# A change to a kernel

A Trainium2 kernel in raw Bass. Each change is traced through the code before it is run; then its result is given, and at the end why.

## The inputs

From the reference program:

~~~python
kernel_name = 'mk_seq_preln_d1_jaxref_r4_0c29ff'
_drawn_inputs = setup_inputs
def setup_inputs(seed: int=0):
    np.random.seed(seed)
    _w = jnp.asarray
    def _L0_attn_setup():
        import jax, jax.numpy as jnp
        import numpy as np
        B, S, D = (2, 512, 512)
        H, HD = (16, 128)
        RD = 64
        ND = HD - RD
        KVR, QR = (128, 256)
        BASE = 10000.0
        NEG = -1e+30
        def _apply_rope(t):
            half = RD // 2
            seq = t.shape[2]
            inv_freq = 1.0 / BASE ** (jnp.arange(half, dtype=jnp.float32) / half)
            ang = jnp.arange(seq, dtype=jnp.float32)[:, None] * inv_freq
            cos, sin = (jnp.cos(ang), jnp.sin(ang))
            t1, t2 = (t[..., :half], t[..., half:])
            return jnp.concatenate([t1 * cos - t2 * sin, t1 * sin + t2 * cos], axis=-1)
        key = jax.random.key(seed)
        ks = jax.random.split(key, 9)
        def w(k, shape):
            return jax.random.normal(k, shape, jnp.float32) * shape[0] ** (-0.5)
        return {'x': jax.random.normal(ks[0], (B, S, D), jnp.float32), 'Wq_down': w(ks[1], (D, QR)), 'Wq_up': w(ks[2], (QR, H * ND)), 'Wq_rope': w(ks[3], (QR, H * RD)), 'Wkv_down': w(ks[4], (D, KVR)), 'Wk_up': w(ks[5], (KVR, H * ND)), 'Wk_rope': w(ks[6], (D, H * RD)), 'Wv_up': w(ks[7], (KVR, H * HD)), 'Wo': w(ks[8], (H * HD, D))}
    _L0_attn_in = _L0_attn_setup()
    def _L0_ffn_setup():
        import jax, jax.numpy as jnp
        import numpy as np
        D_MODEL = 512
        D_EXPERT = 2048
        EPS = 1e-08
        def ternary_quant(w):
            scale = jnp.mean(jnp.abs(w)) + EPS
            q = jnp.clip(jnp.round(w / scale), -1.0, 1.0) * scale
            return w + jax.lax.stop_gradient(q - w)
        key = jax.random.key(seed)
        k_x, k_up, k_gate, k_down = jax.random.split(key, 4)
        std_in = 1.0 / np.sqrt(D_MODEL)
        std_exp = 1.0 / np.sqrt(D_EXPERT)
        return {'x': jax.random.normal(k_x, (4, 512, D_MODEL), dtype=jnp.float32), 'W_up': jax.random.normal(k_up, (D_EXPERT, D_MODEL), dtype=jnp.float32) * std_in, 'W_gate': jax.random.normal(k_gate, (D_EXPERT, D_MODEL), dtype=jnp.float32) * std_in, 'W_down': jax.random.normal(k_down, (D_MODEL, D_EXPERT), dtype=jnp.float32) * std_exp}
    _L0_ffn_in = _L0_ffn_setup()
    _d = {'L0_attn_x': _L0_attn_in['x'], 'L0_attn_Wq_down': _L0_attn_in['Wq_down'], 'L0_attn_Wq_up': _L0_attn_in['Wq_up'], 'L0_attn_Wq_rope': _L0_attn_in['Wq_rope'], 'L0_attn_Wkv_down': _L0_attn_in['Wkv_down'], 'L0_attn_Wk_up': _L0_attn_in['Wk_up'], 'L0_attn_Wk_rope': _L0_attn_in['Wk_rope'], 'L0_attn_Wv_up': _L0_attn_in['Wv_up'], 'L0_attn_Wo': _L0_attn_in['Wo'], 'L0_ffn_W_up': _L0_ffn_in['W_up'], 'L0_ffn_W_gate': _L0_ffn_in['W_gate'], 'L0_ffn_W_down': _L0_ffn_in['W_down']}
    _x0 = _d['L0_attn_x']
    _d['L0_attn_x'] = jax.random.normal(jax.random.fold_in(jax.random.key(seed), 1), (1, 2048, 512), dtype=_x0.dtype)
    del _x0
    return _d
def setup_inputs(seed=0):
    import zlib
    import numpy as np
    out = dict(_drawn_inputs(seed))
    spreads = {}
    factors = {}
    for name, (base, spread) in spreads.items():
        noise = np.random.default_rng([zlib.crc32(name.encode()), seed]).standard_normal(out[name].shape)
        drawn = base * np.exp(spread * noise) if base else spread * noise
        out[name] = jnp.asarray(drawn.astype(out[name].dtype))
    for name, factor in factors.items():
        out[name] = (out[name] * factor).astype(out[name].dtype)
    return out
~~~

## The kernel

This version passes the check below. Parts that the changes do not touch are left out, as marked.

~~~python
from contextlib import ExitStack
import numpy as np
import concourse.bass as bass
from concourse import mybir
ALU = mybir.AluOpType
ACT = mybir.ActivationFunctionType
AX_X = mybir.AxisListType.X
F32 = mybir.dt.float32
F32R = mybir.dt.float32r
BF16 = mybir.dt.bfloat16
P = 128
LN_EPS = 1e-5
# ... lines 13 to 15 left out
T, D = 2048, 512
H, HD, RD = 16, 128, 64
# ... lines 18 to 24 left out
CH = 512
NC = T // CH
TC = CH // P
PAIRS = H // 2
# ... lines 29 to 34 left out
def load_pair_weights(sp, hbm, pair_w, pair, loaded):
    cols = bass.ds(pair * P, P)
    for name, s0, k in (("Wq_rope", ROT_Q, KQ), ("Wk_rope", ROT_K, KD), ("Wq_up", PLAIN_Q, KQ), ("Wk_up", PLAIN_K, 1)):
        sp.dma_start(pair_w["raw"][:, s0:s0 + k, :],
                     hbm[name].rearrange("(k p) n -> p k n", p=P)[:, :, cols]).then_inc(loaded, 16)
def pair_views(pair_w, j):
    raw, (hi, lo) = pair_w["raw"], pair_w["split"][j]
# ... lines 42 to 47 left out
def latents(nc, hbm, keep, pair_w, xT, qlatT, kvT):
# ... lines 49 to 53 left out
    with ExitStack() as ctx:
        def sb(name, shape, dt=F32):
            return ctx.enter_context(nc.sbuf_tensor(name, shape, dt))
        def sem(name):
            return ctx.enter_context(nc.semaphore(name))
        x = sb("x", [P, NT, D])
        w_raw = sb("wlat_raw", [P, KD, QR + KVR])
        w = [sb(f"wlat_{n}", [P, KD, QR + KVR], F32R) for n in ("hi", "lo")]
# ... lines 62 to 67 left out
        x_loaded = [sem(f"x_loaded{i}") for i in range(NC)]
# ... lines 69 to 89 left out
        def lat(dst, m, c):
            cols = slice(c * CH, (c + 1) * CH)
# ... lines 92 to 96 left out
        def _(sp):
            for c in range(NC):
                rows = slice(TC * c, TC * (c + 1))
                sp.dma_start(x[:, rows, :], hbm["x"].rearrange("(t p) d -> p t d", p=P)[:, rows, :]
                             ).then_inc(x_loaded[c], 16)
                if c == 0:
                    sp.dma_start(w_raw[:, :, 0:QR],
                                 hbm["Wq_down"].rearrange("(k p) n -> p k n", p=P)).then_inc(wlat_loaded, 16)
                    sp.dma_start(w_raw[:, :, QR:QR + KVR],
                                 hbm["Wkv_down"].rearrange("(k p) n -> p k n", p=P)).then_inc(wlat_loaded, 16)
                    sp.dma_start(ident[:], hbm["ident"]).then_inc(ident_loaded, 16)
            load_pair_weights(sp, hbm, pair_w, 0, pair_loaded)
        @block.vector
        def _(dve):
# ... lines 111 to 114 left out
            def chunk_stats(c):
# ... lines 116 to 119 left out
                rows = slice(TC * c, TC * (c + 1))
                nc.vector.tensor_scalar(std[:, rows], mv[:, rows, 1], LN_EPS, None, ALU.add).then_inc(var_ready, 1)
                dve.wait_ge(std_ready, c + 1)
                nc.vector.reciprocal(rstd[:, rows], std[:, rows]).then_inc(rstd_ready if c else rstd_done, 1)
            for c in range(AHEAD):
# ... lines 125 to 127 left out
                if c == 0:
                    dve.wait_ge(rstd_done, 1)
                    for t in range(TC):
                        nc.vector.tensor_scalar(x[:, t, :], x[:, t, :], mv[:, t, 0:1], rstd[:, t:t + 1],
                                                ALU.subtract, ALU.mult).then_inc(xn_ready, 1)
            for c in range(NC + 2):
                for i in range(TC):
                    if c < NC:
                        t = TC * c + i
                        dve.wait_ge(xt_hi_ready, t + 1)
                        nc.vector.tensor_tensor(xT[1][:, :, t * P:(t + 1) * P],
                                                ps[:, t % 2, :].rearrange("p (k n) -> p k n", k=KD),
                                                xT[0][:, :, t * P:(t + 1) * P].bitcast(F32),
                                                ALU.subtract).then_inc(xt_lo_ready, 1)
                    if 1 <= c <= NC and i < NL:
                        dve.wait_ge(lat_hi_ready, NL * (c - 1) + i + 1)
                        nc.vector.scalar_tensor_tensor(lat(1, i, c - 1), ps[:, LAT0 + i, :], lat_scale(i),
                                                       lat(0, i, c - 1).bitcast(F32), ALU.mult,
                                                       ALU.subtract).then_inc(lat_lo_ready, 1)
# ... lines 147 to 156 left out
        def _(pool):
            pool.wait_ge(wlat_hi_ready, 1)
            nc.gpsimd.tensor_tensor(w[1][:], w_raw[:], w[0][:].bitcast(F32), ALU.subtract).then_inc(wlat_lo_ready, 1)
            for c in range(1, NC):
                pool.wait_ge(rstd_ready, c)
                for t in range(TC * c, TC * (c + 1)):
                    nc.gpsimd.tensor_scalar(x[:, t, :], x[:, t, :], mv[:, t, 0:1], rstd[:, t:t + 1],
                                            ALU.subtract, ALU.mult).then_inc(xn_ready, 1)
# ... lines 165 to 168 left out
        def _(act):
            def root(c):
                rows = slice(TC * c, TC * (c + 1))
                act.wait_ge(var_ready, c + 1)
                nc.scalar.activation(std[:, rows], std[:, rows], ACT.Sqrt).then_inc(std_ready, 1)
            for c in range(AHEAD):
                root(c)
                if c == 0:
                    act.wait_ge(wlat_loaded, 32)
                    nc.scalar.copy(w[0][:], w_raw[:]).then_inc(wlat_hi_ready, 1)
# ... lines 179 to 201 left out
        def _(pe):
# ... lines 203 to 239 left out
def heads_inputs(nc, hbm, keep, pair_w, xT, qlatT, kvT):
# ... lines 241 to 245 left out
    with ExitStack() as ctx:
        def sb(name, shape, dt=F32):
            return ctx.enter_context(nc.sbuf_tensor(name, shape, dt))
        def sem(name):
            return ctx.enter_context(nc.semaphore(name))
# ... lines 251 to 253 left out
        wvT = [sb(f"wvT_{n}", [P, 2, P], F32R) for n in ("hi", "lo")]
        wo_raw = sb("wo_raw", [P, 2, D])
        wo = [sb(f"wo_{n}", [P, 2, D], F32R) for n in ("hi", "lo")]
        wvo_out = sb("wvo_out", [P, 2, D])
        by_cos = sb("by_cos", [P, 2, CH])
        by_sin = sb("by_sin", [P, 2, CH])
        rot_out = sb("rot_out", [P, 2, CH])
        plain_out = sb("plain_out", [P, 2, CH])
        ps = ctx.enter_context(nc.psum_tensor("ps_proj", [P, 8, CH], F32))
        tables_loaded = sem("tables_loaded")
        w_loaded = sem("w_loaded")
        w_hi_ready = sem("w_hi_ready")
        w_lo_ready = sem("w_lo_ready")
        wo_hi_ready = sem("wo_hi_ready")
        wv_landed = sem("wv_landed")
        wv_turned = sem("wv_turned")
        wv_hi_ready = sem("wv_hi_ready")
# ... lines 271 to 277 stand in the diff
        multiplied = sem("multiplied")
# ... lines 279 to 290 stand in the diff
            heads = bass.ds(pair * 2, 2)
            load_pair_weights(sp, hbm, pair_w, pair, w_loaded)
            sp.dma_start(wv_raw[:], hbm["Wv_up"].rearrange("p (h n) -> p h n", n=P)[:, heads, :]
                         ).then_inc(w_loaded, 16)
            sp.dma_start(wo_raw[:], hbm["Wo"].rearrange("(h p) n -> p h n", p=P)[:, heads, :]
                         ).then_inc(w_loaded, 16)
        def split_hi(j):
            for raw, hi, _lo in pair_views(pair_w, j):
                last = nc.scalar.copy(hi, raw)
            last.then_inc(w_hi_ready, 1)
        def split_lo(j):
            for raw, hi, lo in pair_views(pair_w, j):
                last = nc.gpsimd.tensor_tensor(lo, raw, hi.bitcast(F32), ALU.subtract)
            last.then_inc(w_lo_ready, 1)
        block = ctx.enter_context(nc.Block())
        @block.sync
        def _(sp):
            sp.dma_start(cos[:], hbm["cos"]).then_inc(tables_loaded, 16)
            sp.dma_start(sin[:], hbm["sin"]).then_inc(tables_loaded, 16)
            with sp.Fori(0, PAIRS // 2) as i:
                for j in range(2):
                    pair = 2 * i + j
                    following = sp.snap((pair + 1) % PAIRS)
                    for c in range(NC):
                        toks = slice(c * CH, (c + 1) * CH)
                        for g in range(2):
                            sp.wait_ge(rot_done, PER_PAIR * j + 2 * c + g + 1)
                            sp.dma_start(hbm["rotT"][ROT[g][0], bass.ds(pair, 1), :, toks],
                                         rot_out[:, g, :]).then_inc(rot_stored[g], 16)
                        for g in range(2):
                            sp.wait_ge(plain_done, PER_PAIR * j + 2 * c + g + 1)
                            sp.dma_start(hbm["plainT"][PLAIN[g][0], bass.ds(pair, 1), :, toks],
                                         plain_out[:, g, :]).then_inc(plain_stored[g], 16)
# ... lines 324 to 326 left out
                    sp.dma_start(hbm["wvo"].rearrange("(h p) n -> p h n", p=P)[:, bass.ds(2 * following, 2), :],
                                 wvo_out[:]).then_inc(wvo_stored, 16)
# ... lines 329 to 332 left out
        def _(act):
            for s in (*plain_stored, wvo_stored):
                act.sem_inc(s, 16)
            with act.Fori(0, PAIRS // 2) as i:
                for j in range(2):
                    for c in range(NC):
                        if c == NC - 1:
                            act.wait_ge(wv_turned, j + 1)
                            nc.scalar.copy(wvT[0][:], ps[:, WV_BANK, 0:2 * P].rearrange("p (h n) -> p h n", h=2)
                                           ).then_inc(wv_hi_ready, 1)
                        for g in range(2):
                            act.wait_ge(plain_ready, PER_PAIR * j + 2 * c + g + 1)
                            act.wait_ge(plain_stored[g], 16)
                            act.sem_inc(plain_stored[g], -16)
                            nc.scalar.copy(plain_out[:, g, :], ps[:, PLAIN0 + g, :]).then_inc(plain_taken, 1)
# ... lines 348 to 350 left out
                        if c == 1:
                            act.wait_ge(w_loaded, 16 * NW * (j + 1))
                            act.sem_inc(wv_landed, 1)
                            split_hi(1 - j)
                            nc.scalar.copy(wo[0][:], wo_raw[:]).then_inc(wo_hi_ready, 1)
                    act.wait_ge(wvo_ready, j + 1)
                    act.wait_ge(wvo_stored, 16)
                    act.sem_inc(wvo_stored, -16)
                    nc.scalar.copy(wvo_out[:], ps[:, WVO0:WVO0 + 2, :]).then_inc(wvo_copied, 1)
                act.sem_inc(plain_ready, -2 * PER_PAIR)
                act.sem_inc(plain_taken, -2 * PER_PAIR)
# ... lines 362 to 369 stand in the diff
                pool.sem_inc(s, 16)
            with pool.Fori(0, PAIRS // 2) as i:
                for j in range(2):
                    for c in range(NC):
                        for g in range(2):
                            pool.wait_ge(multiplied, PER_PAIR * j + 2 * c + g + 1)
                            pool.wait_ge(rot_stored[g], 16)
                            pool.sem_inc(rot_stored[g], -16)
# ... lines 378 to 381 left out
                            pool.sem_inc(rot_done, 1)
                        if c == 1:
                            pool.wait_ge(w_hi_ready, j + 1)
                            split_lo(1 - j)
# ... lines 386 to 393 stand in the diff
            dve.sem_inc(products_free, 2)
            half = P // 2
            with dve.Fori(0, PAIRS // 2) as i:
                for j in range(2):
                    for c in range(NC):
                        toks = slice(c * CH, (c + 1) * CH)
                        if c == NC - 1:
                            dve.wait_ge(wv_hi_ready, j + 1)
                            nc.vector.tensor_tensor(wvT[1][:],
                                                    ps[:, WV_BANK, 0:2 * P].rearrange("p (h n) -> p h n", h=2),
                                                    wvT[0][:].bitcast(F32), ALU.subtract).then_inc(wv_lo_ready, 1)
# ... lines 405 to 424 left out
        def _(pe):
# ... lines 426 to 468 left out
QCH = 256
TPU = QCH // P
UPH = T // QCH
UNITS = 2 * UPH
# ... lines 473 to 478 stand in the diff
def attention_plan():
    steps = [(u, s) for u in range(UNITS) for s in range(u % UPH + 1)]
    first = [steps.index((u, 0)) for u in range(UNITS)]
    in_turn = {}
    for u in range(UNITS):
        n = u % UPH + 1
# ... lines 485 to 488 left out
    def soften(softmax, count):
        nonlocal softened
        for _ in range(min(count, len(softmax))):
            plan.append(softmax.pop(0))
            softened += 1
    for g in range(TPU * UNITS + 5):
        todo = in_turn.get(g, [])
        score, softmax, out = [], [], []
        if g < TPU * UNITS:
            u, t = divmod(g, TPU)
            score = [("scores", u, t, p) for p in range(len(pieces(u % UPH)))]
        if 0 < g <= TPU * UNITS:
            u, t = divmod(g - 1, TPU)
            softmax = [("exp", u, t, p) for p in range(len(pieces(u % UPH)))]
        if g >= 5:
            out = [("out", *divmod(g - 5, TPU))]
        at = []
        for p in range(len(score)):
            leaves = max(scored + p - RING + 1 - softened, 0)
            at.append(min(max(at[-1] + 1 if at else 0, leaves + 1 if leaves else 0), len(todo)))
        def score_next(k):
            nonlocal scored
            while score and at[0] <= k:
                soften(softmax, scored - RING + 1 - softened)
                plan.append(score.pop(0))
                at.pop(0)
                scored += 1
        if todo and todo[0] in first:
            score_next(0)
            plan.append(("turn", todo[0], *steps[todo[0]]))
            at = [max(x - 1, 0) for x in at]
        for k, n in enumerate(todo + [None]):
# ... lines 521 to 526 left out
            if n is not None:
                plan.append(("values", n, *steps[n]))
            if out:
                plan.append(out.pop(0))
            if n is not None and (n + 1 == len(steps) or n + 1 in first):
# ... lines 532 to 538 stand in the diff
def attention(nc, hbm, keep):
    y, kv, ident = keep["y"], keep["kv"], keep["ident"]
    plan = attention_plan()
    tile_pieces = [(u, t, p) for u in range(UNITS) for t in range(TPU) for p in range(len(pieces(u % UPH)))]
    NPIECES = len(tile_pieces)
    NSTEPS = sum(e[0] == "values" for e in plan)
    piece_no = {x: n for n, x in enumerate(tile_pieces)}
    with ExitStack() as ctx:
        def sb(name, shape, dt=F32):
            return ctx.enter_context(nc.sbuf_tensor(name, shape, dt))
        def sem(name):
            return ctx.enter_context(nc.semaphore(name))
        k_raw, q_raw, w_raw = sb("k_raw", [P, T]), sb("q_raw", [P, T]), sb("wvo_raw", [P, D])
        k = [[sb(f"k_{n}{j}", [P, T], F32R) for n in ("hi", "lo")] for j in range(2)]
        q = [[sb(f"q_{n}{j}", [P, T], F32R) for n in ("hi", "lo")] for j in range(2)]
        w = [[sb(f"wvo_{n}{j}", [P, D], F32R) for n in ("hi", "lo")] for j in range(2)]
        probs = sb("probs", [P, 2, TPU, T])
        turned = [sb(f"turned_{n}", [P, 2, 2, QCH], F32R) for n in ("hi", "lo")]
        o = [sb(f"o_{n}", [P, 2, QCH], F32R) for n in ("hi", "lo")]
        negmax = sb("negmax", [P, 2, RING])
        bias = sb("bias", [P, 2, TPU])
        sums = sb("sums", [P, 4, TPU, RING])
        total = sb("total", [P, 2, TPU])
        share = sb("share", [P, 2, TPU])
        mask_raw = sb("mask_raw", [P, TPU, QCH])
        mask = sb("mask", [P, TPU, QCH], BF16)
        identb = sb("identb", [P, P], BF16)
# ... lines 566 to 577 stand in the diff
        scores_ready = sem("scores_ready")
        max_done = sem("max_done")
        bias_ready = sem("bias_ready")
        exp_done = sem("exp_done")
# ... lines 582 to 593 left out
        def load_qk(sp, pair, head, n, toks, done):
            pr, raw = bass.ds(pair, 1), (q_raw, k_raw)[n]
            sp.dma_start(raw[0:ND, toks], hbm["plainT"][n, pr, ND * head:ND * (head + 1), toks]).then_inc(done, 16)
            for f in range(2):
                r = P // 2 * f + HALF * head
                sp.dma_start(raw[ND + HALF * f:ND + HALF * (f + 1), toks],
                             hbm["rotT"][n, pr, r:r + HALF, toks]).then_inc(done, 16)
        def load_wvo(sp, pair, head, done):
# ... lines 602 to 619 stand in the diff
        def split_lo(pool, j, n, before):
            pool.wait_ge(split_hi_ready, before + n + 1)
            raw, hi, lo = split_views(j, n)
            nc.gpsimd.tensor_tensor(lo, raw, hi.bitcast(F32), ALU.subtract).then_inc(split_ready, 1)
        block = ctx.enter_context(nc.Block())
        @block.sync
        def _(sp):
# ... lines 627 to 639 stand in the diff
                    load_head(sp, i if j == 0 else sp.snap((i + 1) % PAIRS), 1 - j)
# ... lines 641 to 654 stand in the diff
                    for n in range(SPLITS):
                        split_lo(pool, 1 - j, n, SPLITS * j)
                    pool.drain().then_inc(raw_free, 1)
# ... lines 658 to 666 stand in the diff
                        j, n = args
                        split_hi(act, 1 - j, n, j)
                    if kind == "exp":
                        u, t, p = args
                        n = piece_no[u, t, p]
                        first_key, keys = pieces(u % UPH)[p]
                        act.wait_ge(bias_ready, TPU * u + t + 1)
# ... lines 674 to 677 left out
                    if kind == "turn":
                        n, u, s = args
                        act.wait_ge(turn_ready, n + 1)
                        nc.scalar.copy(turned[0][:, n % 2], ps_turn[:, n % 2]).then_inc(turned_hi_ready, 1)
                    if kind == "sums":
                        u, = args
                        act.wait_ge(o_ready, u + 1)
                        nc.scalar.copy(o[0][:, u % 2, :], ps_o[:, u % 2, 0:QCH]).then_inc(o_hi_ready, 1)
                act.sem_inc(k_loaded, -96)
                act.sem_inc(q_loaded, -96)
                act.sem_inc(w_loaded, -32)
                act.sem_inc(bias_ready, -TPU * UNITS)
                act.sem_inc(turn_ready, -NSTEPS)
# ... lines 691 to 697 stand in the diff
                    if kind == "scores":
                        u, t, p = args
                        tile = pieces(u % UPH)
                        n = piece_no[u, t, p]
# ... lines 702 to 711 left out
                    if kind == "turn":
# ... lines 713 to 715 left out
                        nc.vector.tensor_tensor(turned[1][:, n % 2], ps_turn[:, n % 2],
                                                turned[0][:, n % 2].bitcast(F32),
                                                ALU.subtract).then_inc(turned_lo_ready, 1)
                    if kind == "sums":
                        u, = args
                        dve.wait_ge(o_hi_ready, u + 1)
                        nc.vector.tensor_tensor(o[1][:, u % 2, :], ps_o[:, u % 2, 0:QCH],
                                                o[0][:, u % 2, :].bitcast(F32), ALU.subtract).then_inc(o_lo_ready, 1)
                    if kind == "out":
                        u, t = args
                        dve.wait_ge(out_ready, TPU * u + t + 1)
                        if t == 0:
                            nc.vector.tensor_reduce(total[:, u % 2, :], sums[:, u % 4, :, 0:len(pieces(u % UPH))],
                                                    AX_X, ALU.add).then_inc(share_done, 1)
                            dve.wait_ge(share_done, 2 * u + 1)
# ... lines 731 to 736 stand in the diff
                dve.sem_inc(max_done, -maxima)
                dve.sem_inc(turned_hi_ready, -NSTEPS)
                dve.sem_inc(o_hi_ready, -UNITS)
                dve.sem_inc(out_ready, -TPU * UNITS)
                dve.sem_inc(share_done, -2 * UNITS)
        @block.tensor
# ... lines 743 to 748 stand in the diff
                for kind, *args in plan:
                    if kind == "scores":
                        u, t, p = args
                        j, c = divmod(u, UPH)
                        n = piece_no[u, t, p]
# ... lines 754 to 760 stand in the diff
                            last = nc.tensor.matmul(ps_scores[:, n % RING, 0:keys], q[j][x][:, row * P:(row + 1) * P],
                                                    k[j][z][:, first_key:first_key + keys],
                                                    start=(m == 0), stop=(m == 2 and not diagonal))
                        if diagonal:
# ... lines 765 to 767 left out
                    if kind == "turn":
                        n, u, s = args
                        if s == 0:
                            pe.wait_ge(exp_done, RING + piece_no[u, TPU - 1, len(pieces(u % UPH)) - 1] + 1)
                        pe.wait_ge(turned_lo_ready, n + 1)
                        for kb in range(2):
                            for t in range(TPU):
# ... lines 775 to 778 left out
                    if kind == "values":
                        n, u, s = args
                        if s == 0:
                            pe.wait_ge(out_added, 1 + max(TPU * (u - 1), 0))
                        products = [(x, z, kb) for x, z in ((0, 0), (1, 0), (0, 1)) for kb in range(2)]
                        for m, (x, z, kb) in enumerate(products):
# ... lines 785 to 788 left out
                            last = nc.tensor.matmul(ps_o[:, u % 2, 0:QCH], kv[x][:, 2 * s + kb, :],
                                                    turned[z][:, n % 2, kb, :],
                                                    start=(s == 0 and m == 0),
                                                    stop=(s == u % UPH and m == len(products) - 1))
                        if s == u % UPH:
                            last.then_inc(o_ready, 1)
# ... lines 795 to 801 stand in the diff
                        for m, (x, z) in enumerate(parts(0, 1)):
                            last = nc.tensor.matmul(ps_o[:, u % 2, :], o[x][:, u % 2, t * P:(t + 1) * P], w[u // UPH][z][:],
                                                    start=(m == 0), stop=(m == 2))
                        last.then_inc(out_ready, 1)
                pe.sem_inc(split_ready, -2 * SPLITS)
# ... lines 807 to 810 left out
                pe.sem_inc(out_added, -TPU * UNITS)
ET = E // P
QUARTERS = 4
def ternary_weights(nc, hbm, keep, ffn):
    y, ident = keep["y"], keep["ident"]
    wT, scale, mv, rstd = ffn["wT"], ffn["scale"], ffn["mv"], ffn["rstd"]
    QW = D * E // P // QUARTERS
    sources = (hbm["W_up"].rearrange("(r p) n -> p r n", p=P),
               hbm["W_gate"].rearrange("(r p) n -> p r n", p=P),
               hbm["W_down"].rearrange("(r p) n -> p r n", p=P))
    with ExitStack() as ctx:
        def sb(name, shape, dt=F32):
            return ctx.enter_context(nc.sbuf_tensor(name, shape, dt))
        def sem(name):
            return ctx.enter_context(nc.semaphore(name))
        raw = [sb(f"ternary_raw{m}", [P, QUARTERS, QW]) for m in range(2)]
# ... lines 827 to 836 left out
        loaded = [[sem(f"ternary_loaded{b}{q}") for q in range(QUARTERS)] for b in range(2)]
# ... lines 838 to 853 left out
        def _(sp):
            for m in range(3):
                for q in range(QUARTERS):
# ... lines 857 to 859 left out
                    sp.dma_start(raw[m % 2][:, q, :].rearrange("p (r n) -> p r n", r=n),
                                 sources[m][:, n * q:n * (q + 1), :]).then_inc(loaded[m % 2][q], 16)
        @block.gpsimd
        def _(pool):
            nc.gpsimd.memset(ones[:], 1.0).then_inc(ones_ready, 1)
        @block.scalar
        def _(act):
            nc.scalar.copy(identb[:], ident[:]).then_inc(identb_ready, 1)
            act.wait_ge(var_ready, 1)
            nc.scalar.activation(std[:], std[:], ACT.Sqrt).then_inc(std_ready, 1)
            def abs_sum(m, q):
                act.wait_ge(loaded[m % 2][q], 16 * (m // 2 + 1))
# ... lines 872 to 877 left out
            for m in range(3):
                for q in range(QUARTERS):
                    if m < 2:
                        abs_sum(m + 1, q)
                    for b in range(4):
# ... lines 883 to 889 left out
                        nc.scalar.copy(put, turned).then_inc(signs_copied, 1)
# ... lines 891 to 894 left out
        def _(dve):
# ... lines 896 to 903 left out
            for m in range(3):
# ... lines 905 to 915 left out
                for q in range(QUARTERS):
# ... lines 917 to 923 left out
                    nc.vector.scalar_tensor_tensor(signs[:, n % 2, :], raw[m % 2][:, q, :], bound[:, m, 0:1], below,
                                                   ALU.is_gt, ALU.subtract).then_inc(signs_ready, 1)
        @block.tensor
        def _(pe):
            pe.wait_ge(ones_ready, 1)
            pe.wait_ge(identb_ready, 1)
            for m in range(3):
# ... lines 931 to 933 left out
                for q in range(QUARTERS):
                    n = QUARTERS * m + q
                    pe.wait_ge(signs_ready, n + 1)
                    for b in range(4):
                        if n:
                            pe.wait_ge(signs_copied, 4 * (n - 1) + b + 1)
                        for r in range(4):
                            at = (r * D + b * P) if m < 2 else (4 * b + r) * P
# ... lines 942 to 944 left out
def feed_forward(nc, hbm, keep, ffn, out):
# ... lines 946 to 949 left out
    with ExitStack() as ctx:
        def sb(name, shape, dt=F32):
            return ctx.enter_context(nc.sbuf_tensor(name, shape, dt))
        def sem(name):
            return ctx.enter_context(nc.semaphore(name))
        xn = sb("xn3", [P, 2, D])
        hT = [sb(f"hT_{n}", [P, 2, KD, CH], F32R) for n in ("hi", "lo")]
        gated = sb("gated", [P, CH])
        hidden = sb("hidden", [P, CH])
        hid = [sb(f"hidden_{n}", [P, 2, CH], F32R) for n in ("hi", "lo")]
# ... lines 960 to 984 left out
        def _(dve):
            def normalise(chunk, t):
                row = bass.ds(chunk * TC + t, 1)
                nc.vector.tensor_scalar(xn[:, t % 2, :], y[:, row, :], mv[:, row, 0], rstd[:, row],
                                        ALU.subtract, ALU.mult).then_inc(xn_ready, 1)
            def h_low(slot, t, count):
                dve.wait_ge(h_hi_ready, count)
                nc.vector.tensor_tensor(h_tile(1, slot, t), turned(), h_tile(0, slot, t).bitcast(F32),
                                        ALU.subtract).then_inc(h_lo_ready, 1)
# ... lines 994 to 999 left out
            with dve.Fori(0, NC) as i:
                following, slot = dve.snap((i + 1) % NC), dve.snap((i + 1) % 2)
                for e in range(ET):
# ... lines 1003 to 1009 left out
                    nc.vector.tensor_tensor(hid[1][:, e % 2, :], hidden[:], hid[0][:, e % 2, :].bitcast(F32),
                                            ALU.subtract).then_inc(hid_lo_ready, 1)
# ... lines 1012 to 1028 left out
        def _(sp):
# ... lines 1030 to 1037 left out
        def _(act):
            def h_high(slot, t, count):
                act.wait_ge(turn_ready, count)
                nc.scalar.copy(h_tile(0, slot, t), turned()).then_inc(h_hi_ready, 1)
# ... lines 1042 to 1044 left out
            with act.Fori(0, NC) as i:
                slot = act.snap((i + 1) % 2)
                for e in range(ET):
# ... lines 1048 to 1051 left out
                    nc.scalar.copy(hid[0][:, e % 2, :], hidden[:]).then_inc(hid_hi_ready, 1)
# ... lines 1053 to 1058 left out
        def _(pe):
# ... lines 1060 to 1104 left out
def program(nc, hbm, out):
    hbm["plainT"] = nc.dram_tensor("plainT", [2, PAIRS, P, T], F32, kind="Internal").ap()
    hbm["rotT"] = nc.dram_tensor("rotT", [2, PAIRS, P, T], F32, kind="Internal").ap()
    hbm["wvo"] = nc.dram_tensor("wvo", [H * P, D], F32, kind="Internal").ap()
    def sb(owner, name, shape, dt=F32):
        return owner.enter_context(nc.sbuf_tensor(name, shape, dt))
    def two(owner, name, shape):
        return [sb(owner, f"{name}_{n}", shape, F32R) for n in ("hi", "lo")]
    with ExitStack() as ctx:
        keep = {"ident": sb(ctx, "ident", [P, P])}
        place = nc.sbuf_base
        keep["y"] = sb(ctx, "y", [P, NT, D])
        qlatT = [nc.alloc_sbuf_tensor_at(f"qlatT_{n}", [P, KQ, T], F32R, offset=place + i * KQ * T * 4)
# ... lines 1118 to 1123 stand in the diff
                          "split": [two(c2, f"pair{j}", [P, NSL, P]) for j in range(2)]}
                latents(nc, hbm, keep, pair_w, xT, qlatT, kvT)
                heads_inputs(nc, hbm, keep, pair_w, xT, qlatT, kvT)
            attention(nc, hbm, keep)
# ... lines 1128 to 1130 left out
        ternary_weights(nc, hbm, keep, ffn)
        feed_forward(nc, hbm, keep, ffn, out)
def constants():
# ... lines 1134 to 1138 left out
    query = np.arange(QCH).reshape(TPU, P).T[:, :, None]
# ... lines 1140 to 1142 left out
def kernel(**inputs):
# ... lines 1144 to 1151 left out
    hbm = {n: nc.dram_tensor(f"in_{n}", a.shape, mybir.dt.from_np(a.dtype), kind="ExternalInput").ap()
# ... lines 1153 to 1157 left out
~~~

## The check

Each version is built for the chip and then run in the instruction-level simulator with its race detector on. The run must end, and the outputs must be finite and agree with the reference within bounds. A version can fail by a data race, a semaphore race, a deadlock, NaN or inf, wrong values, a read of memory that it has not written, or a refusal by the build. The simulator fills memory that was never written with NaN and refuses most reads of bytes that still belong to an earlier tile.

## Change 1, to the kernel above

~~~diff
--- before.py
+++ after.py
@@ -271,7 +271,7 @@
         wv_lo_ready = sem("wv_lo_ready")
         wvo_ready = sem("wvo_ready")
         wvo_copied = sem("wvo_copied")
-        wvo_stored = sem("wvo_stored")
+        rot_stored, plain_stored, wvo_stored = (keep[f"{n}_stored"] for n in ("rot", "plain", "wvo"))
         rot_ready = sem("rot_ready")
         rot_bank_free = sem("rot_bank_free")
         rot_taken = sem("rot_taken")
@@ -279,12 +279,10 @@
         rot_summed = sem("rot_summed")
         products_free = sem("products_free")
         rot_done = sem("rot_done")
-        rot_stored = [sem(f"rot_stored{i}") for i in range(2)]
         plain_ready = sem("plain_ready")
         plain_bank_free = sem("plain_bank_free")
         plain_taken = sem("plain_taken")
         plain_done = sem("plain_done")
-        plain_stored = [sem(f"plain_stored{i}") for i in range(2)]
         NW = PAIR_LOADS + 2
         PER_PAIR = 2 * NC
         def load_weights(sp, pair):
@@ -362,8 +360,6 @@
                 act.sem_inc(w_loaded, -2 * 16 * NW)
                 act.sem_inc(wv_turned, -2)
                 act.sem_inc(wvo_ready, -2)
-            for s in (*plain_stored, wvo_stored):
-                act.wait_ge(s, 16)
         @block.gpsimd
         def _(pool):
             for s in rot_stored:
@@ -386,8 +382,6 @@
                 pool.sem_inc(multiplied, -2 * PER_PAIR)
                 pool.sem_inc(rot_summed, -2 * PER_PAIR)
                 pool.sem_inc(w_hi_ready, -2)
-            for s in rot_stored:
-                pool.wait_ge(s, 16)
         @block.vector
         def _(dve):
             dve.wait_ge(tables_loaded, 32)
@@ -473,6 +467,7 @@
 PIECE = CH
 RING = 4
 SPLITS = 2 * NC + 1
+FIRST = 3
 def pieces(c):
     keys = (c + 1) * QCH
     return [(k, min(PIECE, keys - k)) for k in range(0, keys, PIECE)]
@@ -532,7 +527,7 @@
                 plan.append(("sums", steps[n][0]))
         soften(softmax, len(softmax))
         j, c = divmod(g // TPU, UPH)
-        k = TPU * (c - 2) + g % TPU
+        k = TPU * (c - 3) + g % TPU
         if j < 2 and 0 <= k < SPLITS:
             plan.append(("split", j, k))
     return plan
@@ -566,12 +561,13 @@
         ps_scores = ctx.enter_context(nc.psum_tensor("ps_scores", [P, RING, PIECE], F32))
         ps_turn = ctx.enter_context(nc.psum_tensor("ps_turn", [P, 2, 2, QCH], F32))
         ps_o = ctx.enter_context(nc.psum_tensor("ps_o", [P, 2, D], F32))
-        y_loaded = sem("y_loaded")
+        y_loaded = [sem(f"y_loaded{m}") for m in range(NC)]
         mask_loaded = sem("mask_loaded")
         mask_ready = sem("mask_ready")
         k_loaded, q_loaded, w_loaded = sem("k_loaded"), sem("q_loaded"), sem("wvo_loaded")
-        first_loaded = [sem(f"first_loaded{i}") for i in range(3)]
-        first_hi_done = sem("first_hi_done")
+        first_loaded = [sem(f"first_loaded{i}") for i in range(2)]
+        first_hi_ready, first_lo_ready = sem("first_hi_ready"), sem("first_lo_ready")
+        first_split = sem("first_split")
         raw_free = sem("raw_free")
         split_hi_ready = sem("split_hi_ready")
         split_ready = sem("split_ready")
@@ -602,18 +598,18 @@
             sp.dma_start(w_raw[:], hbm["wvo"].rearrange("(q h p) n -> q h p n", h=2, p=P)[bass.ds(pair, 1), head, :, :]
                          ).then_inc(done, 16)
         def load_head(sp, pair, head):
+            load_wvo(sp, pair, head, w_loaded)
             load_qk(sp, pair, head, 1, slice(0, T), k_loaded)
             load_qk(sp, pair, head, 0, slice(0, T), q_loaded)
-            load_wvo(sp, pair, head, w_loaded)
         def split_views(j, n):
-            if n == 2 * NC:
+            if n == 0:
                 return w_raw[:], w[j][0][:], w[j][1][:]
-            raw, (hi, lo) = (q_raw, q[j]) if n % 2 else (k_raw, k[j])
-            cols = slice(n // 2 * CH, (n // 2 + 1) * CH)
+            raw, (hi, lo) = (k_raw, k[j]) if n % 2 else (q_raw, q[j])
+            cols = slice((n - 1) // 2 * CH, ((n - 1) // 2 + 1) * CH)
             return raw[:, cols], hi[:, cols], lo[:, cols]
         def split_hi(act, j, n, heads_before):
-            if n in (0, 1, 2 * NC):
-                loaded, loads = {0: (k_loaded, 3), 1: (q_loaded, 3), 2 * NC: (w_loaded, 1)}[n]
+            if n < 3:
+                loaded, loads = ((w_loaded, 1), (k_loaded, 3), (q_loaded, 3))[n]
                 act.wait_ge(loaded, 16 * loads * (heads_before + 1))
             raw, hi, _ = split_views(j, n)
             nc.scalar.copy(hi, raw).then_inc(split_hi_ready, 1)
@@ -627,13 +623,16 @@
             for n in (1, 0):
                 load_qk(sp, 0, 0, n, slice(0, CH), first_loaded[0])
             sp.dma_start(mask_raw[:], hbm["mask"]).then_inc(mask_loaded, 16)
+            for s in (*keep["rot_stored"], *keep["plain_stored"], keep["wvo_stored"]):
+                sp.wait_ge(s, 16)
+            load_wvo(sp, 0, 0, first_loaded[0])
             for n in (1, 0):
                 load_qk(sp, 0, 0, n, slice(CH, T), first_loaded[1])
-            load_wvo(sp, 0, 0, first_loaded[2])
-            for m in range(4):
-                sp.dma_start(y[:, 4 * m:4 * m + 4, :],
-                             hbm["x"].rearrange("(t p) d -> p t d", p=P)[:, 4 * m:4 * m + 4, :]
-                             ).then_inc(y_loaded, 16)
+            for m in range(NC):
+                rows = slice(TC * m, TC * (m + 1))
+                sp.dma_start(y[:, rows, :], hbm["x"].rearrange("(t p) d -> p t d", p=P)[:, rows, :]
+                             ).then_inc(y_loaded[m], 16)
+            sp.wait_ge(first_split, 1)
             with sp.Fori(0, PAIRS) as i:
                 for j in range(2):
                     sp.wait_ge(raw_free, j + 1)
@@ -641,14 +640,9 @@
                 sp.sem_inc(raw_free, -2)
         @block.gpsimd
         def _(pool):
-            for n in range(SPLITS):
-                for at, part, loads in ((0, 0, 6), (2, 1, 6), (2 * NC, 2, 1)):
-                    if n == at:
-                        pool.wait_ge(first_loaded[part], 16 * loads)
-                raw, hi, lo = split_views(0, n)
-                nc.gpsimd.tensor_copy(hi, raw).then_inc(first_hi_done, 1)
-                pool.wait_ge(first_hi_done, n + 1)
-                nc.gpsimd.tensor_tensor(lo, raw, hi.bitcast(F32), ALU.subtract).then_inc(split_ready, 1)
+            for n in range(FIRST, SPLITS):
+                split_lo(pool, 0, n, -FIRST)
+            pool.sem_inc(split_hi_ready, FIRST - SPLITS)
             pool.drain().then_inc(raw_free, 1)
             with pool.Fori(0, PAIRS) as i:
                 for j in range(2):
@@ -658,9 +652,17 @@
                 pool.sem_inc(split_hi_ready, -2 * SPLITS)
         @block.scalar
         def _(act):
+            act.wait_ge(first_loaded[0], 16 * 7)
+            for n in range(FIRST):
+                raw, hi, _ = split_views(0, n)
+                nc.scalar.copy(hi, raw).then_inc(first_hi_ready, 1)
             act.wait_ge(mask_loaded, 16)
             nc.scalar.copy(mask[:], mask_raw[:])
             nc.scalar.copy(identb[:], ident[:]).then_inc(mask_ready, 1)
+            act.wait_ge(first_loaded[1], 16 * 6)
+            for n in range(FIRST, SPLITS):
+                raw, hi, _ = split_views(0, n)
+                nc.scalar.copy(hi, raw).then_inc(split_hi_ready, 1)
             with act.Fori(0, PAIRS) as i:
                 for kind, *args in plan:
                     if kind == "split":
@@ -691,7 +693,10 @@
                 act.sem_inc(o_ready, -UNITS)
         @block.vector
         def _(dve):
-            dve.wait_ge(y_loaded, 64)
+            for n in range(FIRST):
+                dve.wait_ge(first_hi_ready, n + 1)
+                raw, hi, lo = split_views(0, n)
+                nc.vector.tensor_tensor(lo, raw, hi.bitcast(F32), ALU.subtract).then_inc(first_lo_ready, 1)
             with dve.Fori(0, PAIRS) as i:
                 maxima = 0
                 for kind, *args in plan:
@@ -731,6 +736,8 @@
                             nc.vector.reciprocal(share[:, u % 2, :], total[:, u % 2, :]).then_inc(share_done, 1)
                             dve.wait_ge(share_done, 2 * u + 2)
                         row = TPU * (u % UPH) + t
+                        if u < UPH and row % TC == 0:
+                            dve.wait_ge(y_loaded[row // TC], 16)
                         nc.vector.scalar_tensor_tensor(y[:, row, :], ps_o[:, u % 2, :], share[:, u % 2, t:t + 1], y[:, row, :],
                                                        ALU.mult, ALU.add).then_inc(out_added, 1)
                 dve.sem_inc(scores_ready, -NPIECES)
@@ -743,6 +750,9 @@
         def _(pe):
             pe.wait_ge(mask_ready, 1)
             pe.sem_inc(exp_done, RING)
+            pe.wait_ge(first_lo_ready, FIRST)
+            pe.sem_inc(split_ready, FIRST)
+            pe.sem_inc(first_split, 1)
             pe.sem_inc(turned_lo_ready, 2)
             pe.sem_inc(out_added, 1)
             with pe.Fori(0, PAIRS) as i:
@@ -754,7 +764,7 @@
                         first_key, keys = pieces(c)[p]
                         row = TPU * c + t
                         if c % 2 == 0 and (t, p) == (0, 0):
-                            pe.wait_ge(split_ready, SPLITS * j + c + 2)
+                            pe.wait_ge(split_ready, SPLITS * j + FIRST + c)
                         pe.wait_ge(exp_done, n + 1)
                         diagonal = first_key + keys == (c + 1) * QCH
                         for m, (x, z) in enumerate(parts(0, 1)):
@@ -795,7 +805,7 @@
                     if kind == "out":
                         u, t = args
                         if t == 0 and u % UPH == 0:
-                            pe.wait_ge(split_ready, SPLITS * (u // UPH + 1))
+                            pe.wait_ge(split_ready, SPLITS * (u // UPH) + 1)
                         if t == 0:
                             pe.wait_ge(o_lo_ready, u + 1)
                         pe.wait_ge(out_added, TPU * u + t + 1)
@@ -1118,6 +1128,9 @@
                  for i, n in enumerate(("hi", "lo"))]
         with ExitStack() as c1:
             keep["kv"] = two(c1, "kv", [P, NT, KVR])
+            for n in ("rot", "plain"):
+                keep[f"{n}_stored"] = [c1.enter_context(nc.semaphore(f"{n}_stored{g}")) for g in range(2)]
+            keep["wvo_stored"] = c1.enter_context(nc.semaphore("wvo_stored"))
             with ExitStack() as c2:
                 xT, kvT = two(c2, "xT", [P, KD, T]), two(c2, "kvT", [P, T])
                 pair_w = {"raw": sb(c2, "pair_raw", [P, NSL, P]),
~~~

### Trace

1. The diff in order.
- `heads_inputs`: `rot_stored`, `plain_stored` and `wvo_stored` come from `keep`. The closing waits at 16 on ACT and on Pool are gone.
- Plan: `FIRST = 3`; split index `TPU * (c - 3) + g % TPU`.
- `attention` semaphores: four `y_loaded`, two `first_loaded`, and new `first_hi_ready`, `first_lo_ready`, `first_split`.
- `load_head`, `split_views`, `split_hi`: w becomes index 0, then k and q chunks.
- SP: two chunk loads and the mask, then waits on the five store semaphores, then the other loads, then `first_split`.
- Pool: the first head's lo for n = 3..8. ACT: all nine hi copies. DVE: lo for n = 0..2 and per-chunk y waits.
- PE: `first_lo_ready`, `sem_inc(split_ready, FIRST)`, `first_split`, changed thresholds.
- `program`: store semaphores live in `c1`.

2. Store semaphore counts. ACT and Pool seed each with 16. Each use waits for 16, subtracts 16, and the next store adds 16. After the last pair each holds or will hold 16 from its last DMA. SP's `sp.wait_ge(s, 16)` is met only by that DMA, and no later line subtracts. `c1` covers both functions, so the names live long enough.

3. DRAM reads before those waits. `load_qk(sp, 0, 0, n, slice(0, CH), first_loaded[0])` reads pair 0, columns 0 to 511, of `plainT` and `rotT`. Were those stores finished? Pair 0's chunk 0 stores were awaited by ACT and Pool before chunk 1 reused `plain_out` and `rot_out`. The stores still open at the end are pair 7, chunk 3. Different bytes. `wvo` pair 0 is the last `wvo` store, since `following` is (7+1)%8 = 0, and `load_wvo` stands after the waits. DRAM is ordered.

4. Startup counts. `first_loaded[0]` gets 3+3+1 = 7 loads and ACT waits 112; `first_loaded[1]` gets 6 and ACT waits 96. Views n = 0, 1, 2 are w, k chunk 0, q chunk 0, all in the first group; n = 3..8 are chunks 1 to 3. DVE waits n+1 on `first_hi_ready`, and PE waits 3 on `first_lo_ready`. No cycle: SP issues all loads before it waits for `first_split`, and that needs only ACT, DVE and PE startup.

5. `split_ready`. PE adds 3 itself, Pool adds 6. Thresholds at j=0: c=0 needs 3, c=2 needs 5 (n = 3, 4, chunk 1 of k and q), c=6 needs 9. At j=1, c=0 needs 12, which is n = 0..2 of the next head. The out threshold 9j+1 covers w. An iteration adds 18 and subtracts 18, leaving 9. PE's own add precedes its waits, so Pool's increments cannot stand in for it.

6. `split_hi_ready`. Could an ACT increment from the loop mix with the first six? `split_lo(pool, 0, n, -FIRST)` waits 1..6, then Pool subtracts 6, then drains and raises `raw_free`. ACT's first loop split waits `w_loaded`, loaded only after `raw_free`. Ordered. DVE's reads of the raw buffers are covered for SP by `first_split`.

7. Moved splits. k = 2(c-3)+g%2 runs 0..8 within c = 3..7, so all nine appear. The w split lands at g = 16j+6. The last out of the other head stands at g = 20 for j=1 and at g = 36 of the previous trip for j=0; DVE waits `out_ready` there before its scores of g = 16j+5, whose bias ACT waits for in the exps at g = 16j+6. PE's read of the old w is therefore over.

8. y. Rows 0, 4, 8, 12 at u < 8 wait `y_loaded[row // TC]`; later rows of the chunk follow on DVE. y overlays `qlatT`, whose PE readers belong to the earlier block.

9. Removed waits and SBUF reuse. They also told that the last stores had finished reading `rot_out`, `plain_out` and `wvo_out` before the stack was freed. Which attention buffers land there, and who writes them before SP's new waits? Offsets per partition from the end of `kv`, in bytes:
- c2: xT 65536, kvT 16384, `pair_w` 5 x 9 x 512 = 23040 (2+4+2+1 slots loaded). `heads_inputs` starts at 104960.
- Lines 251 to 253 are left out. The names used and not declared in print are cos, sin and `wv_raw`. At [P, T], [P, T] and [P, 2, P] they take 17408: 122368.
- wvT 2048, `wo_raw` 4096, wo 8192: `wvo_out` is 136704 to 140800; by_cos and by_sin reach 148992, `rot_out` 153088, `plain_out` 157184.
- Attention: raw buffers 18432, k 32768, q 32768, w 8192 gives 92160; probs to 124928; turned to 133120; o to 137216; small statistics about 208: `mask_raw` is about 137424 to 139472.
`mask_raw` lies inside `wvo_out`, with several hundred bytes of margin below and over a thousand above.

10. Who orders that pair? The last access of `wvo_out` is `sp.dma_start(hbm["wvo"]..., wvo_out[:]).then_inc(wvo_stored, 16)` in the last trip. The next write of those bytes is `sp.dma_start(mask_raw[:], hbm["mask"])`, which stands above `for s in (*keep["rot_stored"], ...)`. Both go out on SP, but the Trainium skill states that DMAs on one queue are not ordered and that the completion semaphore is the only ordering available. The block boundary joins engines; no printed line there waits for a DMA, and the removed waits did exactly that. The mask load can overwrite `wvo_out` while the last store reads it.

11. Other early writes. The chunk loads fill `k_raw` and `q_raw` at 0 to 16384, the old xT, so they miss the open stores. ACT's `mask` and `identb` also lie near `wvo_out`, but ACT first waits 112 on `first_loaded[0]`, which includes `load_wvo`, issued after the store waits. Only the mask DMA escapes.

12. Weighing. Counts, plan order and DRAM accesses close. The remaining fault is an SBUF overlap between the last `wvo_out` store and the `mask_raw` load, with no semaphore between them. It rests on a stack layout with three unseen declarations and on a block end that does not await DMAs. The forecast is a data race, reported as attention begins.

Verdict before the run: it fails with a data race (chance of passing: 33 in 100).

### Result

The version passed the check.

## Why change 1 passed

A near version failed with a data race:

~~~text
RaceCondition: Single-core race (core 0)
WRITE(k_raw) without proper synchronization with prior op READ(k_raw) which is Activation instruction #153, but this WRITE is only synchronized with Activation instructions through #152. The current op is SDMA packets on HWDGE queue of SP (qSPDynamicHW) engines 0,1,2,3,4,5,6,7,8,9,10,11,12,13,14,15 (#215 on engine 0).
Prior Instruction I-1738 : ACT TensorCopy wait:S[first_loaded0]>=96 out=[dt.float32r@k_hi0_set:[[2048, 128], [1, 512]]] in=[dt.float32@k_raw_set:[[2048, 128], [1, 512]]]  update:S[chunk_hi_ready]++1
[cut]
~~~

From that version to this one (the hunks that bear on the fault; 5 others are left out):

~~~diff
--- before.py
+++ after.py
@@ -565,7 +566,7 @@
         mask_ready = sem("mask_ready")
         k_loaded, q_loaded, w_loaded = sem("k_loaded"), sem("q_loaded"), sem("wvo_loaded")
-        first_loaded = [sem(f"first_loaded{i}") for i in range(3)]
-        first_hi_done = sem("first_hi_done")
-        chunk_hi_ready, chunk_lo_ready = sem("chunk_hi_ready"), sem("chunk_lo_ready")
+        first_loaded = [sem(f"first_loaded{i}") for i in range(2)]
+        first_hi_ready, first_lo_ready = sem("first_hi_ready"), sem("first_lo_ready")
+        first_split = sem("first_split")
         raw_free = sem("raw_free")
         split_hi_ready = sem("split_hi_ready")
@@ -623,13 +624,14 @@
                 load_qk(sp, 0, 0, n, slice(0, CH), first_loaded[0])
             sp.dma_start(mask_raw[:], hbm["mask"]).then_inc(mask_loaded, 16)
+            for s in (*keep["rot_stored"], *keep["plain_stored"], keep["wvo_stored"]):
+                sp.wait_ge(s, 16)
+            load_wvo(sp, 0, 0, first_loaded[0])
             for n in (1, 0):
                 load_qk(sp, 0, 0, n, slice(CH, T), first_loaded[1])
-            for s in (*keep["rot_stored"], *keep["plain_stored"], keep["wvo_stored"]):
-                sp.wait_ge(s, 16)
-            load_wvo(sp, 0, 0, first_loaded[2])
             for m in range(NC):
                 rows = slice(TC * m, TC * (m + 1))
                 sp.dma_start(y[:, rows, :], hbm["x"].rearrange("(t p) d -> p t d", p=P)[:, rows, :]
                              ).then_inc(y_loaded[m], 16)
+            sp.wait_ge(first_split, 1)
             with sp.Fori(0, PAIRS) as i:
                 for j in range(2):
@@ -639,12 +641,7 @@
         @block.gpsimd
         def _(pool):
-            for n in range(2, SPLITS):
-                for at, part, loads in ((2, 1, 6), (2 * NC, 2, 1)):
-                    if n == at:
-                        pool.wait_ge(first_loaded[part], 16 * loads)
-                raw, hi, lo = split_views(0, n)
-                nc.gpsimd.tensor_copy(hi, raw).then_inc(first_hi_done, 1)
-                pool.wait_ge(first_hi_done, n - 1)
-                nc.gpsimd.tensor_tensor(lo, raw, hi.bitcast(F32), ALU.subtract).then_inc(split_ready, 1)
+            for n in range(FIRST, SPLITS):
+                split_lo(pool, 0, n, -FIRST)
+            pool.sem_inc(split_hi_ready, FIRST - SPLITS)
             pool.drain().then_inc(raw_free, 1)
             with pool.Fori(0, PAIRS) as i:
@@ -656,11 +653,15 @@
         @block.scalar
         def _(act):
-            act.wait_ge(first_loaded[0], 16 * 6)
-            for n in range(2):
+            act.wait_ge(first_loaded[0], 16 * 7)
+            for n in range(FIRST):
                 raw, hi, _ = split_views(0, n)
-                nc.scalar.copy(hi, raw).then_inc(chunk_hi_ready, 1)
+                nc.scalar.copy(hi, raw).then_inc(first_hi_ready, 1)
             act.wait_ge(mask_loaded, 16)
             nc.scalar.copy(mask[:], mask_raw[:])
             nc.scalar.copy(identb[:], ident[:]).then_inc(mask_ready, 1)
+            act.wait_ge(first_loaded[1], 16 * 6)
+            for n in range(FIRST, SPLITS):
+                raw, hi, _ = split_views(0, n)
+                nc.scalar.copy(hi, raw).then_inc(split_hi_ready, 1)
             with act.Fori(0, PAIRS) as i:
                 for kind, *args in plan:
@@ -693,8 +694,8 @@
         @block.vector
         def _(dve):
-            for n in range(2):
-                dve.wait_ge(chunk_hi_ready, n + 1)
+            for n in range(FIRST):
+                dve.wait_ge(first_hi_ready, n + 1)
                 raw, hi, lo = split_views(0, n)
-                nc.vector.tensor_tensor(lo, raw, hi.bitcast(F32), ALU.subtract).then_inc(chunk_lo_ready, 1)
+                nc.vector.tensor_tensor(lo, raw, hi.bitcast(F32), ALU.subtract).then_inc(first_lo_ready, 1)
             with dve.Fori(0, PAIRS) as i:
                 maxima = 0
@@ -750,6 +751,7 @@
             pe.wait_ge(mask_ready, 1)
             pe.sem_inc(exp_done, RING)
-            pe.wait_ge(chunk_lo_ready, 2)
-            pe.sem_inc(split_ready, 2)
+            pe.wait_ge(first_lo_ready, FIRST)
+            pe.sem_inc(split_ready, FIRST)
+            pe.sem_inc(first_split, 1)
             pe.sem_inc(turned_lo_ready, 2)
             pe.sem_inc(out_added, 1)
~~~

The place most easily broken is reuse of the raw buffers. In the near version ACT copied chunk 0 of k and q, yet `raw_free` came from Pool alone, whose work covered n = 2 onwards. SP's next head load could therefore overwrite `k_raw` with nothing ordering it after ACT's copy. The message names that pair: the SP write against ACT I-1738, `out=k_hi0`, `in=k_raw`, waiting `first_loaded0>=96`, ordered only through ACT #152.

Here SP passes `sp.wait_ge(first_split, 1)` before its loop. PE raises it after `pe.wait_ge(first_lo_ready, FIRST)`; DVE raises that count after `dve.wait_ge(first_hi_ready, n + 1)`, which ACT's copies raise. So ACT's and DVE's reads of n = 0..2 precede the overwrite. For n = 3..8, Pool's `split_lo(pool, 0, n, -FIRST)` waits `split_hi_ready` at 1..6, then drains and raises `raw_free`.

The counts agree: 3 from PE plus 6 from Pool make 9; the thresholds for the scores are 3, 5, 7, 9 for the first head and 12 upwards for the second; each trip adds and subtracts 18. The deciding rule, that an overwrite must be ordered after the prior read, is the message's.

The trace in hindsight. Steps 9 and 10 were not supported, and step 12 built the failed forecast on them. Step 9 placed `mask_raw` inside `wvo_out` by taking sizes for three undeclared tensors; its 208 bytes of statistics do follow from the printed declarations. Step 10 then held that the mask load stood unordered against the last `wvo_out` store, and that "no printed line there waits for a DMA" at the block's end. Neither the addresses nor the end of a block were established from print; the pass reports no such race, and does not show either of them false. The passing version still issues the mask load before the store waits, and no run on a chip is shown.

Step 10 also left out part of what the Trainium skill says under "DMA: Bandwidth & Descriptors": within one queue of one DMA engine, when a later descriptor completes, an earlier one has finished reading, though not necessarily writing. The open access of `wvo_out` is a read by an earlier DMA on the same queue, so a pass should have stayed a real possibility.

Steps 4 and 6 did close the real risk, `raw_free` against ACT's and DVE's first reads, though step 6 gave `first_split` only "DVE's reads" when it also covers ACT's. Step 4's "SP issues all loads" before `first_split` means the startup loads only.

To carry over. When a copy out of a reused load buffer moves to another engine, check that the signal releasing the buffer follows that engine's last read too. Do not forecast a race as likely when it rests on addresses that the printed declarations do not fix.
